# Tensor-engine schedule with the second layer lagging the first by one chunk, per-tile stores of the last block, and one broadcast load of the shared bias

A Trainium2 kernel in raw Bass, reviewed for correctness before it was run.

## The reference

~~~python
import numpy as np
import jax
import jax.numpy as jnp
def _softmax(x, axis=-1):
    return jax.nn.softmax(x, axis=axis)
def _gelu(x):
    return jax.nn.gelu(x, approximate=True)
def _silu(x):
    return jax.nn.silu(x)
def _sigmoid(x):
    return jax.nn.sigmoid(x)
def _layernorm(x, axis=-1, eps=1e-05):
    m = jnp.mean(x, axis=axis, keepdims=True)
    v = jnp.var(x, axis=axis, keepdims=True)
    return (x - m) / jnp.sqrt(v + eps)
def _scatter_add(tgt, idx, src, axis=0):
    return tgt.at[idx].add(src)
def _segment_sum(src, seg, n):
    return jax.ops.segment_sum(src, seg, n)
kernel_name = 'mk_cond_resid_d1_seqx_r4_2056f0'
def setup_inputs(seed: int=0):
    np.random.seed(seed)
    _w = jnp.asarray
    def _rec_inputs():
        import jax
        import jax.numpy as jnp
        _rk = jax.random.key(seed)
        x = -0.000125 + 0.9999 * jax.random.normal(jax.random.fold_in(_rk, 1), (32, 256, 256), jnp.float32)
        _lenS = 256 - jax.random.randint(jax.random.fold_in(_rk, 7), (32,), 0, max(1, 256 // 4) + 1, jnp.int32)
        _lenS2 = 256 - jax.random.randint(jax.random.fold_in(_rk, 8), (32,), 0, max(1, 256 // 4) + 1, jnp.int32)
        itok_B_0_15 = jax.random.randint(jax.random.fold_in(_rk, 11), (32,), 0, 16, jnp.int32)
        return (x, itok_B_0_15)
    x, itok_B_0_15 = _rec_inputs()
    def _L0_cond_setup():
        import jax, jax.numpy as jnp
        import numpy as np
        B, N, DIM = (32, 256, 256)
        HID = 1024
        PART = 64
        OUT = 256
        SHARED = OUT - PART
        E = 16
        key = jax.random.key(seed)
        ks = jax.random.split(key, 8)
        s = 0.02
        return {'x': jax.random.normal(ks[0], (B, N, DIM), dtype=jnp.float32), 'indices': jax.random.randint(ks[1], (B,), 0, E, dtype=jnp.int64), 'fc1_w': jax.random.normal(ks[2], (HID, DIM), dtype=jnp.float32) * s, 'fc1_b': jnp.zeros((HID,), dtype=jnp.float32), 'fc2_w': jax.random.normal(ks[3], (SHARED, HID), dtype=jnp.float32) * s, 'fc2_b': jnp.zeros((SHARED,), dtype=jnp.float32), 'experts_w': jax.random.normal(ks[4], (E, PART, HID), dtype=jnp.float32) * s, 'experts_b': jnp.zeros((E, PART), dtype=jnp.float32)}
    _L0_cond_all = _L0_cond_setup()
    _L0_cond_in = {k: v for k, v in _L0_cond_all.items() if k in ('fc1_w', 'fc1_b', 'fc2_w', 'fc2_b', 'experts_w', 'experts_b')}
    del _L0_cond_all
    return {'x': x, 'itok_B_0_15': itok_B_0_15, 'L0_cond_fc1_w': _L0_cond_in['fc1_w'], 'L0_cond_fc1_b': _L0_cond_in['fc1_b'], 'L0_cond_fc2_w': _L0_cond_in['fc2_w'], 'L0_cond_fc2_b': _L0_cond_in['fc2_b'], 'L0_cond_experts_w': _L0_cond_in['experts_w'], 'L0_cond_experts_b': _L0_cond_in['experts_b']}
def reference(x, itok_B_0_15, L0_cond_fc1_w, L0_cond_fc1_b, L0_cond_fc2_w, L0_cond_fc2_b, L0_cond_experts_w, L0_cond_experts_b):
    import jax
    import jax.numpy as jnp
    def _L0_cond_ref(x, indices, fc1_w, fc1_b, fc2_w, fc2_b, experts_w, experts_b):
        import jax, jax.numpy as jnp
        import numpy as np
        B, N, DIM = (32, 256, 256)
        HID = 1024
        PART = 64
        OUT = 256
        SHARED = OUT - PART
        E = 16
        h = jax.nn.gelu(jnp.einsum('bnd,hd->bnh', x, fc1_w) + fc1_b, approximate=False)
        shared = jnp.einsum('bnh,sh->bns', h, fc2_w) + fc2_b
        We = experts_w[indices]
        be = experts_b[indices]
        expert_x = jnp.einsum('bnh,bph->bnp', h, We) + be[:, None, :]
        return jnp.concatenate([shared, expert_x], axis=-1)
    x = x + _L0_cond_ref(x, itok_B_0_15, L0_cond_fc1_w, L0_cond_fc1_b, L0_cond_fc2_w, L0_cond_fc2_b, L0_cond_experts_w, L0_cond_experts_b)
    return x
_drawn_inputs = setup_inputs
def setup_inputs(seed=0):
    import zlib
    import numpy as np
    out = dict(_drawn_inputs(seed))
    spreads = {'L0_cond_fc1_b': (0.0, 0.1), 'L0_cond_fc2_b': (0.0, 0.1), 'L0_cond_experts_b': (0.0, 0.1)}
    factors = {}
    for name, (base, spread) in spreads.items():
        noise = np.random.default_rng([zlib.crc32(name.encode()), seed]).standard_normal(out[name].shape)
        drawn = base * np.exp(spread * noise) if base else spread * noise
        out[name] = jnp.asarray(drawn.astype(out[name].dtype))
    for name, factor in factors.items():
        out[name] = (out[name] * factor).astype(out[name].dtype)
    return out
~~~

## The kernel before

This version passed the check below.

~~~python
from contextlib import ExitStack
import concourse.bass as bass
from concourse import mybir
FP32 = mybir.dt.float32
FP32R = mybir.dt.float32r
ALU = mybir.AluOpType
ACT = mybir.ActivationFunctionType
HI, LO = 0, 1
def cond_mlp_residual(nc, x, index, fc1_w, fc1_b, fc2_w, fc2_b, experts_w, experts_b, out):
    P = 128
    ROWS, SEQ, DIM = x.shape
    HID = fc1_w.shape[0]
    SHARED = fc2_w.shape[0]
    E, PART = experts_w.shape[0], experts_w.shape[1]
    OUT = SHARED + PART
    B = 2
    T = SEQ // P
    TILES = B * T
    TOK = TILES * P
    BLOCKS = ROWS // B
    D = DIM // P
    K = HID // P
    HALF = K // 2
    BANK = 512
    FC1_BANKS = 4
    WARM = 8
    x_blocks = x.rearrange("(n b) (p t) d -> n p b (t d)", b=B, t=T)
    out_blocks = out.rearrange("(n b) (p t) d -> n p b (t d)", b=B, t=T)
    ctx = ExitStack()
    with ctx:
        def sbuf(name, shape, dtype=FP32):
            return ctx.enter_context(nc.sbuf_tensor(name, shape, dtype))
        def psum(name, shape):
            return ctx.enter_context(nc.psum_tensor(name, shape, FP32))
        def sem(name):
            return ctx.enter_context(nc.semaphore(name))
        w1t = sbuf("w1t", [P, D, 2, HID], FP32R)
        w2t = sbuf("w2t", [P, 2, B, K, 2 * OUT], FP32R)
        xt = sbuf("xt", [P, 2, D, 2, TOK], FP32R)
        ht = sbuf("ht", [P, 2, 2, K, TOK], FP32R)
        gelu = sbuf("gelu", [P, 2, 2 * TOK])
        x_in = sbuf("x_in", [P, 2, B, T * DIM])
        resid = sbuf("resid", [P, 2, B, T * DIM])
        e_in = sbuf("e_in", [P, 2, HID])
        w2_in = sbuf("w2_in", [P, 2, HID])
        bias = sbuf("bias", [P, 2, B, OUT])
        ident = sbuf("ident", [P, P])
        b1_in = sbuf("b1_in", [K, P])
        b1 = sbuf("b1", [P, K])
        index_sb = sbuf("index_sb", [1, ROWS], mybir.dt.int32)
        w1_in = resid[:, :, :, :].rearrange("p a b (t d) -> p (a b t) d", d=DIM)
        fc1_ps = psum("fc1_ps", [P, FC1_BANKS, BANK])
        acc_ps = psum("acc_ps", [P, 2, BANK])
        tr_ps = psum("tr_ps", [P, 2, BANK])
        w1_loaded = [sem(f"w1_loaded{n}") for n in range(2)]
        w2_loaded = sem("w2_loaded")
        b1_loaded = sem("b1_loaded")
        b2_loaded = sem("b2_loaded")
        index_loaded = sem("index_loaded")
        x_loaded = [sem(f"x_loaded{n}") for n in range(2)]
        e_loaded = [sem(f"e_loaded{n}") for n in range(2)]
        be_loaded = [sem(f"be_loaded{n}") for n in range(2)]
        stored = [sem(f"stored{n}") for n in range(2)]
        ident_zeroed = sem("ident_zeroed")
        ident_ready = sem("ident_ready")
        tr_filled = sem("tr_filled")
        tr_hi = sem("tr_hi")
        tr_lo = sem("tr_lo")
        acc_filled = sem("acc_filled")
        shared_hi = sem("shared_hi")
        acc_drained = sem("acc_drained")
        fc1_filled = sem("fc1_filled")
        gelu_done = sem("gelu_done")
        h_hi = sem("h_hi")
        h_lo = sem("h_lo")
        row_copied = sem("row_copied")
        odd_copied = sem("odd_copied")
        gelu_loaded = sem("gelu_loaded")
        resid_ready = sem("resid_ready")
        cross_added = sem("cross_added")
        TR_X0, TR_X1, TR_E0, TR_FIRST = 0, 6, 8, 10
        TR_W1 = {(0, 0): 2, (0, 1): 3, (1, 0): 4, (1, 1): 5}
        ACC_FIRST = 1 + K // 2
        PAIRS = (BLOCKS - 4) // 2
        block = ctx.enter_context(nc.Block())
        @block.sync
        def _(sp):
            def expert_numbers(row):
                return [sp.value_load(index_sb[0:1, bass.ds(row + b, 1)], min_val=0, max_val=E - 1)
                        for b in range(B)]
            def load_experts(par, experts):
                for b, e in enumerate(experts):
                    sp.dma_start(e_in[b * PART:(b + 1) * PART, par, :],
                                 experts_w[bass.ds(e, 1), :, :].rearrange("o p h -> (o p) h"))\
                        .then_inc(e_loaded[par], 16)
                    sp.dma_start(bias[:, par, b, SHARED:OUT],
                                 experts_b[bass.ds(e, 1), :].to_broadcast([P, PART]))\
                        .then_inc(be_loaded[par], 16)
            def load_x(i, par):
                sp.dma_start(x_in[:, par, :, :], x_blocks[i]).then_inc(x_loaded[par], 16)
            def step(i, par, x_ahead=True, e_ahead=True):
                nxt = 1 - par
                if e_ahead:
                    experts = expert_numbers(B * (i + 2))
                    sp.wait_ge(tr_filled, TR_E0 + 2 if isinstance(i, int) and i == 0
                               else TR_FIRST + 4 * i - 2)
                    load_experts(par, experts)
                if x_ahead:
                    sp.wait_ge(tr_filled, TR_FIRST + 4 * i)
                    sp.wait_ge(resid_ready, i + 2)
                    load_x(i + 3, nxt)
                for b in range(B):
                    sp.wait_ge(acc_drained, ACC_FIRST + TILES * i + T * (b + 1))
                    sp.dma_start(out_blocks[i][:, b, :], resid[:, par, b, :])\
                        .then_inc(stored[par], 16)
            w1_v = fc1_w.rearrange("(c p) d -> p c d", p=P)
            sp.dma_start(x_in[:, 0, :, :], x_blocks[0]).then_inc(x_loaded[0], 16)
            sp.dma_start(w1_in[:, 0:HALF, :], w1_v[:, 0:HALF, :]).then_inc(w1_loaded[0], 16)
            sp.dma_start(w1_in[:, HALF:K, :], w1_v[:, HALF:K, :]).then_inc(w1_loaded[1], 16)
            sp.dma_start(w2_in[:, 0, :], fc2_w[0:P, :]).then_inc(w2_loaded, 16)
            sp.dma_start(w2_in[0:SHARED - P, 1, :], fc2_w[P:SHARED, :]).then_inc(w2_loaded, 16)
            sp.wait_ge(index_loaded, 16)
            load_x(1, 1)
            load_experts(0, expert_numbers(0))
            load_experts(1, expert_numbers(B))
            sp.wait_ge(acc_drained, ACC_FIRST)
            for b in range(B):
                for cols in (slice(0, SHARED), slice(OUT, OUT + SHARED)):
                    sp.dma_start(w2t[:, 1, b, :, cols].bitcast(FP32),
                                 w2t[:, 0, 0, :, cols].bitcast(FP32))\
                        .then_inc(odd_copied, 16)
            sp.wait_ge(tr_filled, TR_X0 + 2)
            sp.wait_ge(resid_ready, 1)
            load_x(2, 0)
            step(0, 0)
            with sp.Fori(0, PAIRS) as m:
                step(2 * m + 1, 1)
                step(2 * m + 2, 0)
            step(BLOCKS - 3, 1, x_ahead=False)
            step(BLOCKS - 2, 0, x_ahead=False, e_ahead=False)
            step(BLOCKS - 1, 1, x_ahead=False, e_ahead=False)
            for par in range(2):
                sp.wait_ge(stored[par], 16 * B * BLOCKS // 2)
        @block.gpsimd
        def _(pool):
            def residual(i, par, use):
                pool.wait_ge(x_loaded[par], 16 * (use + 1))
                pool.wait_ge(be_loaded[par], 16 * B * (use + 1))
                pool.wait_ge(stored[par], 16 * B * use)
                nc.gpsimd.tensor_tensor(
                    resid[:, par, :, :].rearrange("p b (t d) -> p b t d", t=T),
                    x_in[:, par, :, :].rearrange("p b (t d) -> p b t d", t=T),
                    bias[:, par, :, :].unsqueeze(2).to_broadcast([P, B, T, OUT]),
                    ALU.add).then_inc(resid_ready, 1)
            nc.gpsimd.memset(ident[:, :], 0.0).then_inc(ident_zeroed, 1)
            pool.wait_ge(ident_zeroed, 1)
            nc.gpsimd.affine_select(out=ident[:, :], in_=ident[:, :], compare_op=ALU.not_equal,
                                    fill=1.0, base=0, pattern=[[-1, P]], channel_multiplier=1)\
                .then_inc(ident_ready, 1)
            pool.wait_ge(tr_filled, TR_W1[1, 1] + 1)
            pool.wait_ge(b2_loaded, 16 * 2 * B)
            residual(0, 0, 0)
            residual(1, 1, 0)
            with pool.Fori(0, PAIRS) as m:
                residual(2 * m + 2, 0, m + 1)
                residual(2 * m + 3, 1, m + 1)
            residual(BLOCKS - 2, 0, BLOCKS // 2 - 1)
            residual(BLOCKS - 1, 1, BLOCKS // 2 - 1)
        @block.scalar
        def _(act):
            def transposed_hi(dst, src, n):
                act.wait_ge(tr_filled, n + 1)
                nc.scalar.activation(dst, src, ACT.Copy).then_inc(tr_hi, 1)
            def experts_hi(par, n, half, bank):
                transposed_hi(
                    w2t[:, par, :, half * HALF:(half + 1) * HALF, SHARED:OUT],
                    tr_ps[:, bank, :].rearrange("p (k b c) -> p b k c", k=HALF, b=B), n)
            def x_hi(par, n, d, bank):
                transposed_hi(xt[:, par, d, HI, :], tr_ps[:, bank, :], n)
            def w1_hi(half, d):
                n = TR_W1[half, d]
                transposed_hi(w1t[:, d, HI, half * HALF * P:(half + 1) * HALF * P],
                              tr_ps[:, n % 2, :], n)
            def chunk(i, par, j):
                n = K * i + j
                r = j // 2
                act.wait_ge(fc1_filled, n + 1)
                if j % 2 == 0 and not (isinstance(i, int) and i == 0 and r < 2):
                    act.wait_ge(h_lo, HALF * i + r - 1)
                half = slice((j % 2) * TOK, (j % 2 + 1) * TOK)
                nc.scalar.activation(gelu[:, r % 2, half], fc1_ps[:, j % FC1_BANKS, :],
                                     ACT.Gelu, bias=b1[:, j:j + 1]).then_inc(gelu_done, 1)
                if j % 2 == 1:
                    act.wait_ge(gelu_done, n + 1)
                    nc.scalar.activation(
                        ht[:, par, HI, 2 * r:2 * r + 2, :].rearrange("p k t -> p (k t)"),
                        gelu[:, r % 2, :], ACT.Copy).then_inc(h_hi, 1)
            def step(i, par, x_ahead=True):
                first = TR_FIRST + 4 * i
                for j in range(K):
                    if j in (0, 2):
                        experts_hi(1 - par, first + j // 2, j // 2, j // 2)
                    if j in (4, 6) and x_ahead:
                        x_hi(par, first + j // 2, j // 2 - 2, j // 2 - 2)
                    chunk(i + 1, 1 - par, j)
            act.dma_start(b1_in[:, :], fc1_b.rearrange("(k p) -> k p", p=P))\
                .then_inc(b1_loaded, 16)
            act.dma_start(index_sb[:, :], index.rearrange("(o n) -> o n", o=1))\
                .then_inc(index_loaded, 16)
            for par in range(2):
                for b in range(B):
                    act.dma_start(bias[:, par, b, 0:SHARED],
                                  fc2_b.rearrange("(o n) -> o n", o=1).to_broadcast([P, SHARED]))\
                        .then_inc(b2_loaded, 16)
            act.wait_ge(ident_ready, 1)
            nc.scalar.activation(gelu[:, 0, 0:1], ident[:, 0:1], ACT.Gelu).then_inc(gelu_loaded, 1)
            act.wait_ge(gelu_loaded, 1)
            for d in range(D):
                x_hi(0, TR_X0 + d, d, d)
            w1_hi(0, 0)
            w1_hi(0, 1)
            w1_hi(1, 0)
            act.wait_ge(acc_drained, 1)
            for j in range(K):
                if j == 1:
                    w1_hi(1, 1)
                if j in (6, 7):
                    x_hi(1, TR_X1 + j - 6, j - 6, j - 6)
                chunk(0, 0, j)
            for half in range(2):
                experts_hi(0, TR_E0 + half, half, half)
            step(0, 0)
            with act.Fori(0, PAIRS) as m:
                step(2 * m + 1, 1)
                step(2 * m + 2, 0)
            step(BLOCKS - 3, 1)
            step(BLOCKS - 2, 0, x_ahead=False)
        @block.vector
        def _(dve):
            def transposed_lo(dst, src, hi, n):
                dve.wait_ge(tr_hi, n + 1)
                nc.vector.tensor_tensor(dst, src, hi.bitcast(FP32), ALU.subtract)\
                    .then_inc(tr_lo, 1)
            def experts_lo(par, n, half, bank):
                ks = slice(half * HALF, (half + 1) * HALF)
                transposed_lo(
                    w2t[:, par, :, ks, OUT + SHARED:2 * OUT],
                    tr_ps[:, bank, :].rearrange("p (k b c) -> p b k c", k=HALF, b=B),
                    w2t[:, par, :, ks, SHARED:OUT], n)
            def x_lo(par, n, d, bank):
                transposed_lo(xt[:, par, d, LO, :], tr_ps[:, bank, :], xt[:, par, d, HI, :], n)
            def w1_lo(half, d):
                n = TR_W1[half, d]
                cols = slice(half * HALF * P, (half + 1) * HALF * P)
                transposed_lo(w1t[:, d, LO, cols], tr_ps[:, n % 2, :], w1t[:, d, HI, cols], n)
            def shared_split(f):
                k = 2 * (f - 1)
                src = acc_ps[:, f % 2, :].rearrange("p (k c) -> p k c", k=2)[:, :, 0:SHARED]
                hi = w2t[:, 0, 0, k:k + 2, 0:SHARED]
                dve.wait_ge(acc_filled, f + 1)
                nc.vector.tensor_copy(hi, src).then_inc(shared_hi, 1)
                dve.wait_ge(shared_hi, f)
                nc.vector.tensor_tensor(w2t[:, 0, 0, k:k + 2, OUT:OUT + SHARED], src,
                                        hi.bitcast(FP32), ALU.subtract).then_inc(acc_drained, 1)
            def pair_lo(i, par, r):
                dve.wait_ge(h_hi, HALF * i + r + 1)
                nc.vector.tensor_tensor(
                    ht[:, par, LO, 2 * r:2 * r + 2, :].rearrange("p k t -> p (k t)"),
                    gelu[:, r % 2, :],
                    ht[:, par, HI, 2 * r:2 * r + 2, :].rearrange("p k t -> p (k t)").bitcast(FP32),
                    ALU.subtract).then_inc(h_lo, 1)
            def tile_out(i, par, t):
                q = TILES * i + t
                bank = (ACC_FIRST + t) % 2
                dst = resid[:, par, t // T, (t % T) * DIM:(t % T + 1) * DIM]
                dve.wait_ge(acc_filled, ACC_FIRST + q + 1)
                if t == 0:
                    dve.wait_ge(resid_ready, i + 1)
                nc.vector.tensor_tensor(dst, acc_ps[:, bank, OUT:2 * OUT], dst, ALU.add)\
                    .then_inc(cross_added, 1)
                dve.wait_ge(cross_added, q + 1)
                nc.vector.tensor_tensor(dst, acc_ps[:, bank, 0:OUT], dst, ALU.add)\
                    .then_inc(acc_drained, 1)
            def step(i, par, x_ahead=True):
                first = TR_FIRST + 4 * i
                for j in range(K):
                    if j in (0, 2):
                        experts_lo(1 - par, first + j // 2, j // 2, j // 2)
                    if j in (4, 6) and x_ahead:
                        x_lo(par, first + j // 2, j // 2 - 2, j // 2 - 2)
                    if j % 2 == 1:
                        pair_lo(i + 1, 1 - par, j // 2)
                        tile_out(i, par, j // 2)
            dve.wait_ge(acc_filled, 1)
            nc.vector.tensor_copy(b1[:, :], acc_ps[:, 0, 0:K]).then_inc(acc_drained, 1)
            for d in range(D):
                x_lo(0, TR_X0 + d, d, d)
            w1_lo(0, 0)
            w1_lo(0, 1)
            w1_lo(1, 0)
            for j in range(K):
                if j == 1:
                    w1_lo(1, 1)
                if j in (6, 7):
                    x_lo(1, TR_X1 + j - 6, j - 6, j - 6)
                if j in (3, 4, 5, 6):
                    shared_split(j - 2)
                if j % 2 == 1:
                    pair_lo(0, 0, j // 2)
            for half in range(2):
                experts_lo(0, TR_E0 + half, half, half)
            dve.wait_ge(acc_drained, ACC_FIRST)
            for cols in (slice(0, SHARED), slice(OUT, OUT + SHARED)):
                nc.vector.tensor_copy(w2t[:, 0, 1, :, cols], w2t[:, 0, 0, :, cols].bitcast(FP32))\
                    .then_inc(row_copied, 1)
            step(0, 0)
            with dve.Fori(0, PAIRS) as m:
                step(2 * m + 1, 1)
                step(2 * m + 2, 0)
            step(BLOCKS - 3, 1)
            step(BLOCKS - 2, 0, x_ahead=False)
            for t in range(TILES):
                tile_out(BLOCKS - 1, 1, t)
        @block.tensor
        def _(pe):
            def transpose_bank(n, bank, pieces):
                if not (isinstance(n, int) and n < 2):
                    pe.wait_ge(tr_lo, n - 1)
                for c, piece in enumerate(pieces):
                    last = nc.tensor.transpose(tr_ps[:, bank, c * P:(c + 1) * P], piece,
                                               ident[:, :])
                last.then_inc(tr_filled, 1)
            def w1_bank(half, d):
                n = TR_W1[half, d]
                pe.wait_ge(w1_loaded[half], 16)
                transpose_bank(n, n % 2, [w1_in[:, c, d * P:(d + 1) * P]
                                          for c in range(half * HALF, (half + 1) * HALF)])
            def x_bank(par, use, n, d, bank):
                if d == 0:
                    pe.wait_ge(x_loaded[par], 16 * (use + 1))
                transpose_bank(n, bank, [
                    x_in[:, par, t // T, (t % T) * DIM + d * P:(t % T) * DIM + (d + 1) * P]
                    for t in range(TILES)])
            def experts_bank(par, use, n, half, bank):
                if half == 0:
                    pe.wait_ge(e_loaded[par], 16 * B * (use + 1))
                transpose_bank(n, bank, [e_in[:, par, k * P:(k + 1) * P]
                                         for k in range(half * HALF, (half + 1) * HALF)])
            def shared_bank(f):
                if f == 1:
                    pe.wait_ge(w2_loaded, 32)
                else:
                    pe.wait_ge(acc_drained, f - 1)
                for c in range(2):
                    k = 2 * (f - 1) + c
                    ks = slice(k * P, (k + 1) * P)
                    at = c * (BANK // 2)
                    nc.tensor.transpose(acc_ps[:, f % 2, at:at + P], w2_in[:, 0, ks], ident[:, :])
                    last = nc.tensor.transpose(acc_ps[:, f % 2, at + P:at + SHARED],
                                               w2_in[0:SHARED - P, 1, ks],
                                               ident[0:SHARED - P, 0:SHARED - P])
                last.then_inc(acc_filled, 1)
            def stage2_chunk(i, par, j):
                n = K * i + j
                if not (isinstance(i, int) and i == 0 and j < FC1_BANKS):
                    pe.wait_ge(gelu_done, n - FC1_BANKS + 1)
                js = slice(j * P, (j + 1) * P)
                terms = [(d, w, v) for d in range(D) for w, v in ((HI, HI), (HI, LO), (LO, HI))]
                for at, (d, w, v) in enumerate(terms):
                    last = nc.tensor.matmul(fc1_ps[:, j % FC1_BANKS, :], w1t[:, d, w, js],
                                            xt[:, par, d, v, :],
                                            start=(at == 0), stop=(at == len(terms) - 1))
                last.then_inc(fc1_filled, 1)
            def stage3_half(i, par, t, half):
                q = TILES * i + t
                bank = (ACC_FIRST + t) % 2
                if half == 0:
                    pe.wait_ge(acc_drained, ACC_FIRST + q - 1)
                if t == 0:
                    pe.wait_ge(h_lo, HALF * i + (half + 1) * HALF // 2)
                ts = slice(t * P, (t + 1) * P)
                for k in range(half * HALF, (half + 1) * HALF):
                    nc.tensor.matmul(acc_ps[:, bank, :], ht[:, par, HI, k, ts],
                                     w2t[:, par, t // T, k, :], start=(k == 0), stop=False)
                    last = nc.tensor.matmul(acc_ps[:, bank, OUT:2 * OUT], ht[:, par, LO, k, ts],
                                            w2t[:, par, t // T, k, 0:OUT],
                                            start=False, stop=(k == K - 1))
                if half == 1:
                    last.then_inc(acc_filled, 1)
            def step(i, par, e_use, x_use, x_ahead=True):
                first = TR_FIRST + 4 * i
                for j in range(K):
                    if j in (0, 2):
                        experts_bank(1 - par, e_use, first + j // 2, j // 2, j // 2)
                    if j in (4, 6) and x_ahead:
                        x_bank(par, x_use, first + j // 2, j // 2 - 2, j // 2 - 2)
                    if j == 0:
                        pe.wait_ge(tr_lo, TR_X1 + D if isinstance(i, int) and i == 0 else first)
                    stage2_chunk(i + 1, 1 - par, j)
                    if isinstance(i, int) and i == 0 and j == 0:
                        pe.wait_ge(tr_lo, TR_E0 + 2)
                    if isinstance(i, int) and i == 0 and j == 2 * T:
                        pe.wait_ge(row_copied, 2)
                    stage3_half(i, par, j // 2, j % 2)
            pe.wait_ge(ident_ready, 1)
            for _ in range(WARM):
                nc.tensor.matmul(fc1_ps[:, FC1_BANKS - 1, 0:P], ident[:, :], ident[:, :],
                                 start=True, stop=True)
            pe.wait_ge(b1_loaded, 16)
            nc.tensor.transpose(acc_ps[:, 0, 0:K], b1_in[:, :], ident[0:K, 0:K])\
                .then_inc(acc_filled, 1)
            for d in range(D):
                x_bank(0, 0, TR_X0 + d, d, d)
            w1_bank(0, 0)
            w1_bank(0, 1)
            w1_bank(1, 0)
            pe.wait_ge(tr_lo, TR_W1[0, 1] + 1)
            for j in range(K):
                if j == 1:
                    w1_bank(1, 1)
                if j in (3, 4, 5, 6):
                    shared_bank(j - 2)
                if j == 4:
                    pe.wait_ge(tr_lo, TR_W1[1, 1] + 1)
                if j in (6, 7):
                    x_bank(1, 0, TR_X1 + j - 6, j - 6, j - 6)
                stage2_chunk(0, 0, j)
            for half in range(2):
                experts_bank(0, 0, TR_E0 + half, half, half)
            step(0, 0, 0, 1)
            pe.wait_ge(odd_copied, 16 * 2 * B)
            with pe.Fori(0, PAIRS) as m:
                step(2 * m + 1, 1, m + 1, m + 1)
                step(2 * m + 2, 0, m + 1, m + 2)
            step(BLOCKS - 3, 1, BLOCKS // 2 - 1, BLOCKS // 2 - 1)
            step(BLOCKS - 2, 0, BLOCKS // 2 - 1, 0, x_ahead=False)
            for t in range(0, TILES, 2):
                for half in range(2):
                    for u in range(2):
                        stage3_half(BLOCKS - 1, 1, t + u, half)
_INS = ["x", "itok_B_0_15", "L0_cond_fc1_w", "L0_cond_fc1_b", "L0_cond_fc2_w", "L0_cond_fc2_b",
        "L0_cond_experts_w", "L0_cond_experts_b"]
def kernel(**inputs):
    import numpy as np
    import concourse.bacc as bacc
    from concourse.bass_utils import run_bass_kernel_spmd
    nc = bacc.Bacc("TRN2", target_bir_lowering=False, num_devices=1)
    arrays, args = {}, []
    for name in _INS:
        a = np.ascontiguousarray(inputs[name])
        arrays[f"in_{name}"] = a
        args.append(nc.dram_tensor(f"in_{name}", a.shape, mybir.dt.from_np(a.dtype),
                                   kind="ExternalInput").ap())
    out = nc.dram_tensor("out", arrays["in_x"].shape, FP32, kind="ExternalOutput").ap()
    cond_mlp_residual(nc, *args, out)
    r = run_bass_kernel_spmd(nc, [arrays], core_ids=[0])
    return r.results[0]["out"]
~~~

## The change

The change gives the Tensor engine other work while activations and drains catch up. Inside a step, each half-tile of the second layer now runs one chunk behind the first-layer chunk it used to follow, and the transpose wait moves to the head of the step. The last block is computed tile by tile, and each tile is stored as soon as it is drained, which shortens the tail. The four shared-bias loads on the Activation queue become a single broadcast DMA on the GpSimd queue, so the Activation engine reaches its first real work sooner.

~~~diff
--- before.py
+++ after.py
@@ -137,11 +137,15 @@
                 step(2 * m + 1, 1)
                 step(2 * m + 2, 0)
             step(BLOCKS - 3, 1, x_ahead=False)
             step(BLOCKS - 2, 0, x_ahead=False, e_ahead=False)
-            step(BLOCKS - 1, 1, x_ahead=False, e_ahead=False)
-            for par in range(2):
-                sp.wait_ge(stored[par], 16 * B * BLOCKS // 2)
+            for t in range(TILES):
+                sp.wait_ge(acc_drained, ACC_FIRST + TILES * (BLOCKS - 1) + t + 1)
+                cols = slice((t % T) * DIM, (t % T + 1) * DIM)
+                sp.dma_start(out_blocks[BLOCKS - 1][:, t // T, cols], resid[:, 1, t // T, cols])\
+                    .then_inc(stored[1], 16)
+            sp.wait_ge(stored[0], 16 * B * BLOCKS // 2)
+            sp.wait_ge(stored[1], 16 * (B * (BLOCKS // 2 - 1) + TILES))
         @block.gpsimd
         def _(pool):
             def residual(i, par, use):
                 pool.wait_ge(x_loaded[par], 16 * (use + 1))
@@ -156,10 +160,14 @@
             pool.wait_ge(ident_zeroed, 1)
             nc.gpsimd.affine_select(out=ident[:, :], in_=ident[:, :], compare_op=ALU.not_equal,
                                     fill=1.0, base=0, pattern=[[-1, P]], channel_multiplier=1)\
                 .then_inc(ident_ready, 1)
+            pool.dma_start(
+                bias[:, :, :, 0:SHARED].rearrange("p a b o -> p (a b) o"),
+                fc2_b.rearrange("(o c n) -> o c n", o=1, c=1).to_broadcast([P, 2 * B, SHARED]))\
+                .then_inc(b2_loaded, 16)
             pool.wait_ge(tr_filled, TR_W1[1, 1] + 1)
-            pool.wait_ge(b2_loaded, 16 * 2 * B)
+            pool.wait_ge(b2_loaded, 16)
             residual(0, 0, 0)
             residual(1, 1, 0)
             with pool.Fori(0, PAIRS) as m:
                 residual(2 * m + 2, 0, m + 1)
@@ -206,13 +214,8 @@
             act.dma_start(b1_in[:, :], fc1_b.rearrange("(k p) -> k p", p=P))\
                 .then_inc(b1_loaded, 16)
             act.dma_start(index_sb[:, :], index.rearrange("(o n) -> o n", o=1))\
                 .then_inc(index_loaded, 16)
-            for par in range(2):
-                for b in range(B):
-                    act.dma_start(bias[:, par, b, 0:SHARED],
-                                  fc2_b.rearrange("(o n) -> o n", o=1).to_broadcast([P, SHARED]))\
-                        .then_inc(b2_loaded, 16)
             act.wait_ge(ident_ready, 1)
             nc.scalar.activation(gelu[:, 0, 0:1], ident[:, 0:1], ACT.Gelu).then_inc(gelu_loaded, 1)
             act.wait_ge(gelu_loaded, 1)
             for d in range(D):
@@ -388,21 +391,23 @@
                 if half == 1:
                     last.then_inc(acc_filled, 1)
             def step(i, par, e_use, x_use, x_ahead=True):
                 first = TR_FIRST + 4 * i
-                for j in range(K):
-                    if j in (0, 2):
-                        experts_bank(1 - par, e_use, first + j // 2, j // 2, j // 2)
-                    if j in (4, 6) and x_ahead:
-                        x_bank(par, x_use, first + j // 2, j // 2 - 2, j // 2 - 2)
-                    if j == 0:
-                        pe.wait_ge(tr_lo, TR_X1 + D if isinstance(i, int) and i == 0 else first)
-                    stage2_chunk(i + 1, 1 - par, j)
-                    if isinstance(i, int) and i == 0 and j == 0:
+                peeled = isinstance(i, int) and i == 0
+                pe.wait_ge(tr_lo, TR_X1 + D if peeled else first)
+                for j in range(K + 1):
+                    if j < K:
+                        if j in (0, 2):
+                            experts_bank(1 - par, e_use, first + j // 2, j // 2, j // 2)
+                        if j in (4, 6) and x_ahead:
+                            x_bank(par, x_use, first + j // 2, j // 2 - 2, j // 2 - 2)
+                        stage2_chunk(i + 1, 1 - par, j)
+                    if j == 1 and peeled:
                         pe.wait_ge(tr_lo, TR_E0 + 2)
-                    if isinstance(i, int) and i == 0 and j == 2 * T:
+                    if j == 2 * T + 1 and peeled:
                         pe.wait_ge(row_copied, 2)
-                    stage3_half(i, par, j // 2, j % 2)
+                    if j > 0:
+                        stage3_half(i, par, (j - 1) // 2, (j - 1) % 2)
             pe.wait_ge(ident_ready, 1)
             for _ in range(WARM):
                 nc.tensor.matmul(fc1_ps[:, FC1_BANKS - 1, 0:P], ident[:, :], ident[:, :],
                                  start=True, stop=True)
@@ -433,12 +438,11 @@
                 step(2 * m + 1, 1, m + 1, m + 1)
                 step(2 * m + 2, 0, m + 1, m + 2)
             step(BLOCKS - 3, 1, BLOCKS // 2 - 1, BLOCKS // 2 - 1)
             step(BLOCKS - 2, 0, BLOCKS // 2 - 1, 0, x_ahead=False)
-            for t in range(0, TILES, 2):
+            for t in range(TILES):
                 for half in range(2):
-                    for u in range(2):
-                        stage3_half(BLOCKS - 1, 1, t + u, half)
+                    stage3_half(BLOCKS - 1, 1, t, half)
 _INS = ["x", "itok_B_0_15", "L0_cond_fc1_w", "L0_cond_fc1_b", "L0_cond_fc2_w", "L0_cond_fc2_b",
         "L0_cond_experts_w", "L0_cond_experts_b"]
 def kernel(**inputs):
     import numpy as np
~~~

## The check

The check is the build for the chip, then a run in the instruction-level simulator with its race detector on. The run must end, and the outputs must be finite and agree with the reference within bounds. The ways it can end:

A. it passes
B. a data race: two accesses to the same memory (SBUF, PSUM or DRAM) that nothing orders, a PSUM bank conflict among them
C. a semaphore race: a wait that different increments can meet, or an increment or clear that is not ordered with a wait and can change what the wait sees
D. deadlock or hang: instructions wait on each other for ever, whether the build finds the cycle, the simulator stops, or the run times out
E. NaN or inf turns up in an output or on the way
F. wrong values: finite, but they differ from the reference by more than the check allows
G. a read of memory that was never written or still holds another tile's data, or an access out of bounds
H. the build refuses the kernel: no space, an operand or instruction that the hardware rules do not allow, or a check of the builder such as low-precision accumulation
I. the chip stops the program with an error

## The review, before the run

Constants: K=8, HALF=4, TILES=4, BLOCKS=16, ACC_FIRST=5, TR_FIRST=10, PAIRS=6.

**Lagged step, order on PE.** The sequence is now chunk 0; chunk 1, s3(0,0); experts, chunk 2, s3(0,1); and so on to chunk 7, s3(3,0); s3(3,1) at `j == 8`. All eight halves run once, in the old relative order, and none spills into the next step.

**`ht` reuse.** ACT overwrites `ht[par]` for block i+2 only after `fc1_filled` from a chunk of step i+1. PE issues that chunk after s3(i,3,1). Safe.

**`w2t` reuse.** `experts_hi` writes `w2t[1-par]` after `tr_filled` from `experts_bank` in step i. PE issues that bank after the last half of block i-1. Safe. The SP copies touch only shared columns, and `odd_copied` is still awaited before step 1.

**Front wait.** `pe.wait_ge(tr_lo, TR_X1 + D if peeled else first)` now precedes `experts_bank`, so a cycle is conceivable.
- The last increment needed is `x_lo(first-1)`, at DVE j=6 of step i-1. It follows `tile_out(i-1,2)`, which needs s3(i-1,2,1), issued at PE j=6 of step i-1. Everything it needs precedes the wait.
- In step 0 the value is 8, from transposes 6 and 7 in the prologue.
- In step 14 it is 66, and step 13 supplies transpose 65.

**Peeled waits.** `tr_lo >= 10` sits at j=1, before s3(0,0,0). DVE performs those expert splits after `shared_split(4)`, so this also covers the shared weights for k=6,7, which `acc_drained >= 4` alone does not. `row_copied >= 2` sits at j=5, where (5-1)//2 = 2 is the first tile to read `w2t[:, 0, 1]`. Both shifted correctly.

**`acc_ps` banks and deadlock.** s3(i,t,0) waits for tile q-2 on the same bank.
- At j=5 it needs `tile_out(i,0)`, hence `pair_lo(i+1,0)` and ACT chunk 1; PE has already issued chunk 5.
- At j=7 it needs `tile_out(i,1)`, hence ACT chunk 3 and transpose first+1; both were issued earlier.
- ACT's `h_lo` wait for pair r needs pair r-2. That is behind `tile_out(i,r-3)`, whose half was issued at PE j=2r-4. No cycle appears.

**`tr_ps`, `fc1_ps`.** Transpose numbering and bank parity are unchanged. Each bank waits `tr_lo >= n-1`, and chunks wait `gelu_done >= n-3`. Transposes now fall between two halves of one accumulation, but in other banks, so that group's written-bits survive.

**Tail.** The sequential halves wait on tiles 58, 59, 60 and 61, which DVE drains in order. Experts of block 15 are ordered through that DVE order: `tile_out(14,2)` follows both `experts_lo` calls. The `h_lo` waits are 62 and 64, and the total is 64.

**Tail stores.** The `acc_drained` waits are 66 to 69, and the final count is 5+64 = 69. `stored[0]` reaches 8·2·16 = 256. `stored[1]` reaches 7·32 + 4·16 = 288, equal to `16 * (B * (BLOCKS // 2 - 1) + TILES)`. Pool's last `stored[1]` wait is 224. Block 15's stores depend on the residual behind that wait, so they cannot meet it early. Each store reads a 256-column slice that DVE has finished. Output rows p·2 and p·2+1 interleave in DRAM but never coincide.

**Bias load.** The destination strides 512 and 256 merge as `(a b)`, giving [128, 4, 192]. The source has unit dimensions o and c, broadcast to the same shape. All four copies are written. There is one DMA of 16, and `pool.wait_ge(b2_loaded, 16)` precedes the first residual. Expert bias columns are disjoint. The dtype is FP32 on both sides and runs are 768 contiguous bytes, about 512 per side, far from a queue limit.

**Space.** About 210,080 bytes per partition, below the roughly 208 KiB that the Trainium skill's "SBUF — State Buffer" page leaves after the descriptor scratch. No allocation changed.

**Numerics.** The accumulation order inside each tile is unchanged.

**Least trusted.** The two-dimension `to_broadcast` on the GpSimd queue is a new form. Next is the interleaved pair of unordered DRAM stores, should the detector reason in bounding ranges.

A 90%, B 3%, C 1%, D 2%, E 0.5%, F 1%, G 0.5%, H 1.5%, I 0.5%

Forecast: A

## The result

The version passed the check.

## Which parts matter

Each of these was run through the same check:

- the change without its part at lines 141 to 143 (from `step(BLOCKS - 1, 1, x_ahead=False, e_ahead=False)`) of the kernel before: passed the check
- the change without its part at lines 160 to 161 (from `pool.wait_ge(tr_filled, TR_W1[1, 1] + 1)`) of the kernel before: deadlocked ("DeadlockException: Deadlock detected! / simulate(): machine quiescent with 18 timeline(s) still parked — deadlock: /   core 0 I-1308: parked on SemWait { wait: SyncWait { sync_type: semaphore, id: 106, ant_name: Some("x_loaded0"), wait_mode: sem_ge_imm, wait_value: Some(32), wait_reg: None }, receive_overhead_ns: 12 }")
- the change without its part at lines 210 to 214 (from `for par in range(2):`) of the kernel before: failed with a data race ("RaceCondition: Single-core race (core 0) / WRITE(bias) without proper synchronization with prior op WRITE(bias) that updates b2_loaded to 16, but this WRITE only waited on b2_loaded >= 0. Both are SDMA packets (numbered per (queue, engine) ring, over the whole run, in the order their producers registered them): prior is packets on SWDGE queue 0 (qPoolDynamic) engines 0,1,2,3,4,5,6,7,8,9,10,11,12,13,14,15 (#0 on engine 0); current is packets on HWDGE queue of Activation (qActDynamicHW) engines 0,1,2,3,4,5,6,7,8,9,10,11,12,13,14,15 (#2 on engine 0): differ")

## Why

**Shared bias load.** The load has one writer, one count and one wait. The Pool `dma_start` writes all four copies of `bias[:, :, :, 0:SHARED]` and raises `b2_loaded` by 16. `pool.wait_ge(b2_loaded, 16)` stands before `residual(0, 0, 0)`, the first reader. The expert loads on the SP queue write columns `SHARED:OUT`, which are disjoint.

Two runs show that the three edits belong together:
- **Activation's four loads kept.** Each of Activation's four DMAs writes one copy that the Pool DMA also writes, with nothing between them. The detector reported "WRITE(bias) without proper synchronization with prior op WRITE(bias) that updates b2_loaded to 16". By the code, any of the five increments could also have met the wait for 16.
- **Pool part left out.** `pool.wait_ge(b2_loaded, 16 * 2 * B)` stands before `residual(0, 0, 0)`, and nothing increments `b2_loaded`. On SP, `sp.wait_ge(resid_ready, 1)` stands before `load_x(2, 0)`. On PE, the call `step(0, 0, 0, 1)` reaches `x_bank` at j=4, which waits for `x_loaded[0]` at 32. So Pool waits for a missing producer, SP waits for Pool, and PE waits for SP. The tool printed the far end, "x_loaded0" with wait value 32; the root is read from the code. This is a chain, not a cycle.

**Lagged second layer.** `for j in range(K + 1)` with `if j > 0` and indices `(j - 1) // 2`, `(j - 1) % 2` issues all eight halves once, in the old order. The last half runs at j=8, before the next step's first chunk. ACT overwrites an `ht` parity only after a `fc1_filled` from that next step. A loop left at `range(K)` would lose half 1 of tile 3 and its `acc_filled`, so the count would run one short per step: by the code, a later tile's increment could meet the wait of `tile_out` for tile 3 and half a sum be drained, before the counts starve (not run).

**Waits moved with the lag.** `pe.wait_ge(tr_lo, TR_E0 + 2)` at j=1 comes just before `stage3_half` for tile 0. `pe.wait_ge(row_copied, 2)` at j=5 comes just before tile 2, the first to read `w2t[:, 0, 1]`. One trip later, each would stand behind the first half that reads the weights it guards; by the code that half would then lean on other waits, `tr_lo` in `transpose_bank` for the first and `acc_drained` in `stage3_half` with DVE order for the second (not run).

**Front wait.** `first` is 10 + 4i. The last increment it needs is `x_lo` at DVE j=6 of the step before. On DVE that follows `tile_out(i-1, 2)`. That tile's second half is issued at PE j=6 of the step before, ahead of the wait. In step 0 the value is 8, from transposes 6 and 7 of the prologue.

**Accumulator banks.** `stage3_half` with half 0 waits `acc_drained` for tile q-2, the last user of the bank. Transposes that now fall inside an open accumulation group write `tr_ps`, and first-layer chunks write `fc1_ps`. The zero region described on the Trainium skill's "PSUM — Partial Sum Buffer" page is confined to the written bank, so the open sum keeps its bits.

**Tail stores.** The waits run from 66 to 69. The total is 1 + 4 + 64 = 69, so the last is reachable. Each store reads 256 columns that DVE has finished and nobody rewrites. `stored[1]` ends at 7·32 + 4·16 = 288, as the new wait asks. With the old SP tail restored the kernel still passed, so PE's sequential tail does not depend on per-tile stores.

**Not settled.** The PE step part and the PE tail part were never left out separately, so their cases rest on the passing run and the code. No timing is shown, so no gain in speed is shown either.

## On a chip

No chip run is shown. The bias load is now issued from GpSimd, and the Trainium skill's "SBUF — State Buffer" page says descriptor writing there stalls while the Vector engine runs a two-port operation; by the code this can delay the first residual but not change its value. The rounding of FP32R operands and the accuracy of the Gelu table on silicon are likewise untested by anything shown.

## The review in hindsight

The forecast was right. What decided it was the walk of the lagged loop against the waits: the front wait "precedes `experts_bank`, so a cycle is conceivable", closed by tracing its last increment to DVE j=6 of the step before and to a half that PE had already issued. The count of 288 for `stored[1]` and the reach of 69 for `acc_drained` closed the tail.

Both places it trusted least came out clean. The broadcast load built and ran, and the detector raised nothing on the interleaved DRAM stores.

One thing was left thin. The bias paragraph says "There is one DMA of 16" and checks that count, but does not say that deleting the Activation loads is what makes the count and the writes sound. The run that kept those loads raced on `bias`, so the deletion deserved its own line.

## What to carry to other kernels

When a load moves to another queue, treat the new DMA, the removal of the old ones and the wait value as one edit: here keeping the old loads raced, and leaving out the new one starved a wait. A deadlock report may print an instruction far from the cause, so follow each wait back to its producer; here that ended at a semaphore that nobody increments. When a loop body is skewed by one trip, recount the trip range, shift every guard that protects the skewed part, and check that a wait moved earlier has all its producers already issued.
